# A change to a kernel

A Trainium2 kernel in raw Bass. Each change is traced through the code before it is run; then its result is given, and at the end why.

## The inputs

The reference program's inputs, by name, type and shape:

~~~text
x: float32 [16, 512, 512]
ctx_1024: float32 [16, 120, 512]
cond_1024: float32 [16, 512]
L0_xcond_Wq: float32 [512, 512]
L0_xcond_bq: float32 [512]
L0_xcond_Wkv: float32 [512, 1024]
L0_xcond_bkv: float32 [1024]
L0_xcond_Wp: float32 [512, 512]
L0_xcond_bp: float32 [512]
L0_xcond_Wss_q: float32 [512, 1024]
L0_xcond_bss_q: float32 [1024]
L0_xcond_Wss_kv: float32 [512, 1024]
L0_xcond_bss_kv: float32 [1024]
~~~

## The kernel

This version passes the check below. Parts that the changes do not touch are left out, as marked.

~~~python
import concourse.bass as bass
from concourse import mybir
from contextlib import ExitStack
def adaln_cross_attention_kernel(
    nc: bass.Bass,
    x: bass.AP,
    ctx_kv: bass.AP,
    cond: bass.AP,
    Wq: bass.AP,
    bq: bass.AP,
    Wkv: bass.AP,
    bkv: bass.AP,
# ... lines 13 to 19 left out
):
    f32, f32r = mybir.dt.float32, mybir.dt.float32r
    ALU, ACT, AX = mybir.AluOpType, mybir.ActivationFunctionType, mybir.AxisListType
    P = 128
    NB, L, D = x.shape
    KV = ctx_kv.shape[1]
    NH = 16
    DH = D // NH
    NC = D // P
    NT = L // P
    HG = P // DH
    EPS = 1e-5
    SCALE = float(DH) ** -0.5
    UNITS = NB * NC
    PAIR = 2 * NC
    GB = 4
# ... lines 36 to 41 stand in the diff
    X_AHEAD = XT_AHEAD + 2
    assert NC == NT == HG == 4 and 3 * DH == 96
    x_tiles = x.rearrange("b (t p) n -> (b t) p n", p=P)
    out_tiles = out.rearrange("b (t p) n -> (b t) p n", p=P)
    k_scratch = nc.dram_tensor("k_scratch", [NC, HG, 3 * DH, 1 + NB, KV], f32, kind="Internal").ap()[:, :, :, 1:, :]
    v_scratch = nc.dram_tensor("v_scratch", [NB, KV, D], f32, kind="Internal").ap()
    ctx = ExitStack()
    with ctx:
        def sb(name, shape, dt=f32, where=ctx):
            return where.enter_context(nc.sbuf_tensor(name, shape, dt))
        def sem(name):
            return ctx.enter_context(nc.semaphore(name))
        with ExitStack() as early:
            wss = [sb("wss_kv", [P, NC, 2 * D], f32, early), sb("wss_q", [P, NC, 2 * D], f32, early)]
# ... lines 56 to 59 left out
        stack = sb("stack", [P, 2, 2, HG, L], f32r)
        qT = sb("qT", [P, 2, 2, 2, L], f32r)
# ... lines 62 to 65 left out
        onorm = sb("onorm", [P, 2, L])
        rsum = sb("rsum", [P, L])
        xaff = sb("xaff", [P, 2, L])
        kst = sb("kst", [P, 2, HG, KV], f32r)
        kh = sb("kh", [P, 2, KV], f32r)
        kbd = sb("kbd", [P, 2, HG, KV], f32r)
        vt = sb("vt", [P, 2, D])
        bp_bc = sb("bp_bc", [P, D])
        ident = sb("ident", [P, P])
        ones = sb("ones", [P, DH])
        headmask = sb("headmask", [P, HG])
        minus_half = sb("minus_half", [P, 4])
# ... lines 78 to 84 stand in the diff
        bst = sb("bst", [P, 4, 6])
        mv = sb("mv", [P, 2, 4, 2])
        rstd = sb("rstd", [P, 2, 4])
        mneg = sb("mneg", [P, HG, NT], f32r)
        mT = sb("mT", [HG * NT, 2, P], f32r)
        def wk(hl, k):
# ... lines 91 to 110 stand in the diff
        s_ctx = sem("s_ctx_in")
# ... lines 112 to 125 stand in the diff
        s_store = [sem(f"s_y_stored{n}") for n in range(4)]
        s_kst = [sem("s_kst_in0"), sem("s_kst_in1")]
        s_kh = [sem("s_kh_in0"), sem("s_kh_in1")]
        s_v = [sem("s_v_in0"), sem("s_v_in1")]
        s_qst = [sem("s_qstack_in0"), sem("s_qstack_in1")]
        s_mst = [sem("s_mstack_in0"), sem("s_mstack_in1")]
        (u_qproj, u_qhi, u_qlo, u_kbd, u_smax, u_mneg, u_mt, u_mtc, u_st, u_exp, u_av, u_lnsum, u_rsum, u_rerr,
         u_onorm, u_ohi, u_olo, u_out, u_resb, u_y, u_xt, u_xaff, u_xlo) = (sem("u_" + n) for n in (
            "qproj qhi qlo kbd smax mneg mt mtcopied st exp av lnsum rsum rerr onorm outhi outlo out "
            "resbiased y xt xaff xlo").split())
# ... lines 136 to 143 stand in the diff
                self.static = isinstance(i, int)
            def has(self, d):
                return not self.static or 0 <= PAIR * self.i + self.k + d < UNITS
            def unit(self, d):
                return self.i * PAIR + (self.k + d)
            def batch(self, d):
# ... lines 150 to 152 left out
            def wait(self, eng, s, d, per=1, base=0):
                if not self.static:
                    eng.wait_ge(s, self.i * (PAIR * per) + ((self.k + d + 1) * per + base))
                    return
                n = min(PAIR * self.i + self.k + d + 1, UNITS)
                if n > 0:
                    eng.wait_ge(s, n * per + base)
            def wait_batch(self, eng, s, d, back=0):
# ... lines 161 to 166 left out
            def wait_units_of_batch(self, eng, s, d, back=0):
# ... lines 168 to 171 left out
                if n > 0:
                    eng.wait_ge(s, n)
            def wait_ring(self, eng, sems, d, dmas=1):
                m = len(sems)
                s = sems[(self.k + d) % m]
                if not self.static:
                    eng.wait_ge(s, self.i * (PAIR // m * 16 * dmas) + ((self.k + d) // m + 1) * 16 * dmas)
                    return
                n = (PAIR * self.i + self.k + d) // m + 1
                if n > 0:
                    eng.wait_ge(s, n * 16 * dmas)
            def wait_pair(self, eng, sems, d, dmas):
                m = (self.k + d) // 2
                n = PAIR // 4 * self.i + m // 2 + 1
                if not self.static or n > 0:
                    eng.wait_ge(sems[m % 2], n * (16 * dmas))
            def wait_batch_dma(self, eng, sems, d):
                bk = (self.k + d) // NC
                if not self.static:
# ... lines 191 to 198 stand in the diff
                    step(Step(i, k))
            for k in range(-1, PAIR + OUT_BEHIND):
                step(Step(NB // 2 - 1, k))
        @block.sync
        def _(sp):
            sp.dma_start(crow, cond).then_inc(s_cond, 16)
# ... lines 205 to 240 stand in the diff
                    if t.static and PAIR * t.i + t.k + d == 0:
                        sp.wait_ge(s_whi, 4)
                        sp.wait_ge(s_wlo, 4)
# ... lines 244 to 249 stand in the diff
                    sp.dma_start(vt[0:KV, par, :], v_scratch[bass.ds(t.batch(2), 1)].rearrange("a t n -> (a t) n"))\
                      .then_inc(s_v[par], 16)
                if t.has(2):
                    t.wait(sp, u_kbd, 0)
                    sp.dma_start(f(kh[:, t.k % 2, :]), k_scratch[t.chunk(2), :, 0:DH, bass.ds(t.batch(2), 1), :])\
                      .then_inc(s_kh[t.k % 2], 16)
                if t.has(1):
                    par = (t.k + 1) % 2
                    t.wait(sp, u_st, -1)
                    sp.dma_start(f(kst[0:3 * DH, par]),
                                 k_scratch[t.chunk(1), :, :, bass.ds(t.batch(1), 1), :]
                                 .rearrange("j r b n -> r j (b n)")).then_inc(s_kst[par], 16)
                q = Q_AHEAD
                if t.has(q) and (t.k + q) % 2:
                    par = ((t.k + q) // 2) % 2
                    t.wait(sp, u_qlo, q)
                    for s, hl in enumerate((HI, HI, LO)):
                        for j in range(HG):
                            sp.dma_start(f(stack[DH * s:DH * (s + 1), par, :, j, :]),
                                         f(qT[DH * j:DH * (j + 1), par, :, hl, :])).then_inc(s_qst[par], 16)
                if t.has(-OUT_BEHIND):
                    t.wait(sp, u_y, -OUT_BEHIND)
                    slot = (t.k - OUT_BEHIND) % 4
                    sp.dma_start(out_tiles[bass.ds(t.unit(-OUT_BEHIND), 1)].rearrange("a p n -> (a p) n"),
                                 xres[:, slot, :]).then_inc(s_store[slot], 16)
                if t.has(-3):
                    if not (t.static and PAIR * t.i + t.k - 3 < 4):
                        t.wait_ring(sp, s_store, -7)
# ... lines 278 to 284 stand in the diff
        def _(pool):
            gp = nc.gpsimd
            gp.memset(ident[:, :], 0.0).then_inc(s_ident, 1)
            pool.wait_ge(s_ident, 1)
            gp.affine_select(out=ident[:, :], in_=ident[:, :], compare_op=ALU.not_equal, fill=1.0, base=0,
                             pattern=[[-1, P]], channel_multiplier=1).then_inc(s_ident, 1)
            pool.wait_ge(s_ident, 2)
            gp.memset(headmask[:, :], 1.0).then_inc(s_mask, 1)
            pool.wait_ge(s_mask, 1)
            gp.affine_select(out=headmask[:, :], in_=headmask[:, :], compare_op=ALU.is_ge, fill=0.0, base=0,
                             pattern=[[-DH, HG]], channel_multiplier=1).then_inc(s_mask, 1)
            pool.wait_ge(s_mask, 2)
            gp.affine_select(out=headmask[:, :], in_=headmask[:, :], compare_op=ALU.is_ge, fill=0.0, base=DH - 1,
# ... lines 298 to 314 stand in the diff
                if t.has(1):
                    par = (t.k + 1) % 2
                    t.wait_ring(pool, s_kh, 1)
                    t.wait(pool, u_smax, -1)
                    gp.tensor_tensor(kbd[:, par],
                                     f(kh[:, par, :]).rearrange("p (a n) -> p a n", a=1).broadcast_to([P, HG, KV]),
                                     headmask[:, :].rearrange("p (j a) -> p j a", a=1).broadcast_to([P, HG, KV]),
                                     ALU.mult).then_inc(u_kbd, 1)
                w = XT_AHEAD - 1
                if t.has(w):
                    par, k = ((t.k + w) // NC) % 2, t.chunk(w)
                    t.wait(pool, u_xaff, w)
                    gp.tensor_tensor(xT[:, LO, par, k, :], xaff[:, (t.k + w) % 2, :], f(xT[:, HI, par, k, :]),
                                     ALU.subtract).then_inc(u_xlo, 1)
                if t.has(-2):
                    t.wait(pool, u_ohi, -2)
                    gp.tensor_tensor(outT[:, LO, (t.k - 2) % (2 * NC), :], onorm[:, t.k % 2, :],
                                     f(outT[:, HI, (t.k - 2) % (2 * NC), :]), ALU.subtract).then_inc(u_olo, 1)
                if t.has(XT_AHEAD + 1) and t.chunk(XT_AHEAD + 1) == 0:
                    par = ((t.k + XT_AHEAD + 1) // NC) % 2
                    t.wait_batch(pool, b_aggr, XT_AHEAD + 1)
                    gp.tensor_tensor(rstd[:, par, :], mv[:, par, :, 1], eps4[:, :], ALU.add).then_inc(b_vareps, 1)
                    t.wait_batch(pool, b_vareps, XT_AHEAD + 1)
                    gp.tensor_tensor(rstd[:, par, :], rstd[:, par, :], minus_half[:, :], ALU.pow).then_inc(b_rstd, 1)
                if t.has(-5):
                    slot = (t.k - 5) % 4
                    t.wait_ring(pool, s_xres, -5)
                    gp.tensor_tensor(xres[:, slot, :], xres[:, slot, :], bp_bc[:, :], ALU.add).then_inc(u_resb, 1)
            steps(pool, step)
        @block.scalar
        def _(act):
            sc = nc.scalar
            sc.preload_act_table_set("natural_log_exp_and_others")
# ... lines 348 to 373 stand in the diff
                    t.wait_pair(act, s_qst, q - 4, 3 * HG)
                    sc.activation(qT[:, ((t.k + q) // 2) % 2, t.k % 2, HI, :], pA[:, :], ACT.Identity,
                                  bias=vecs[:, 16 + t.chunk(q):17 + t.chunk(q)]).then_inc(u_qhi, 1)
                if t.has(-1):
                    t.wait(act, u_st, -1)
                    t.wait(act, u_av, -2)
                    sc.activation(probs[0:KV, :, :], S[0:KV, :, :], ACT.Exp, scale=SCALE).then_inc(u_exp, 1)
                if t.has(-2):
                    t.wait(act, u_onorm, -2)
                    t.wait(act, u_out, -7)
                    sc.activation(outT[:, HI, (t.k - 2) % (2 * NC), :], onorm[:, t.k % 2, :], ACT.Copy)\
                      .then_inc(u_ohi, 1)
                if t.has(0):
                    t.wait(act, u_mt, 0)
                    t.wait_ring(act, s_mst, -2)
                    sc.activation(mT[:, t.k % 2, :], pA[0:HG * NT, 0:P], ACT.Copy).then_inc(u_mtc, 1)
                    t.wait(act, u_mtc, 0)
                    t.wait(act, u_st, -2)
                    act.dma_start(f(stack[3 * DH:KS, (t.k // 2) % 2, t.k % 2]), f(mT[:, t.k % 2, :]))\
                      .then_inc(s_mst[t.k % 2], 16)
                if t.has(-1):
                    t.wait(act, u_av, -1)
                    t.wait(act, u_onorm, -2)
                    sc.activation(rsum[:, :], pD[:, :], ACT.Ln).then_inc(u_lnsum, 1)
                    t.wait(act, u_lnsum, -1)
                    sc.activation(rsum[:, :], rsum[:, :], ACT.Exp, scale=-1.0).then_inc(u_rsum, 1)
                w = XT_AHEAD
                if t.has(w):
                    par, k = ((t.k + w) // NC) % 2, t.chunk(w)
                    t.wait(act, u_xt, w)
                    t.wait_batch(act, b_aff, w)
                    t.wait_units_of_batch(act, u_qproj, w, back=2)
                    t.wait(act, u_xlo, w - 2)
                    for dst in (xT[:, HI, par, k, :], xaff[:, (t.k + w) % 2, :]):
                        last = sc.activation(dst, pB[:, :], ACT.Identity, bias=affb[:, par, NC + k:NC + k + 1],
                                             scale=affb[:, par, k:k + 1])
                    last.then_inc(u_xaff, 1)
            steps(act, step)
        @block.vector
        def _(dve):
            ve = nc.vector
            ve.memset(minus_half[:, :], -0.5)
# ... lines 416 to 421 stand in the diff
            dve.wait_ge(s_cexp, 1)
            ve.tensor_scalar(cexp, cexp, 1.0, None, ALU.add).then_inc(s_cden, 1)
            dve.wait_ge(s_cden, 1)
            ve.reciprocal(cexp, cexp).then_inc(s_crec, 1)
# ... lines 426 to 510 stand in the diff
                    t.wait(dve, u_mt, -1)
                    ve.tensor_reduce(out=mneg[:, :, :].rearrange("p j t -> p t j"),
                                     in_=S[:, :, 0:HG * KV].rearrange("p t (j n) -> p t j n", j=HG),
                                     axis=AX.X, op=ALU.max, negate=True).then_inc(u_mneg, 1)
                if t.has(-2):
# ... lines 516 to 518 left out
                    ve.tensor_tensor(rsum[:, :], pD[:, :], rsum[:, :], ALU.mult).then_inc(u_rerr, 1)
# ... lines 520 to 530 left out
                if t.has(d) and t.chunk(d) == 0:
                    par = ((t.k + d) // NC) % 2
                    t.wait_batch(dve, b_rstd, d)
                    t.wait(dve, u_xt, d - 1)
                    for tt in range(NT):
                        last = ve.tensor_scalar(h[:, tt, :], xin[:, tt, :], mv[:, par, tt, 0:1],
# ... lines 537 to 539 left out
                new_batch, par = t.has(d) and t.chunk(d) == 0, ((t.k + d) // NC) % 2
                if new_batch:
                    if t.static:
                        dve.wait_ge(s_x, 16 * ((PAIR * t.i + t.k + d) // NC + 1))
                    else:
                        dve.wait_ge(s_x, t.i * 32 + 16 * ((t.k + d) // NC + 1))
                    for tt in range(NT):
                        last = ve.bn_stats(bst[:, tt, :], xin[:, tt, :])
                    last.then_inc(b_stats, 1)
# ... lines 549 to 553 left out
                    for tt in range(NT):
                        last = ve.bn_aggr(mv[:, par, tt, :], bst[:, tt, :])
                    last.then_inc(b_aggr, 1)
                if t.has(-OUT_BEHIND):
                    slot = (t.k - OUT_BEHIND) % 4
# ... lines 559 to 565 stand in the diff
            pe.wait_ge(s_ident, 2)
            pe.wait_ge(s_const, 1)
            pe.wait_ge(s_silu, 1)
            for k in range(NC):
                te.transpose(pA[:, k * NB:(k + 1) * NB], csilu[:, k * P:(k + 1) * P], ident[0:NB, 0:NB])
# ... lines 571 to 620 stand in the diff
                    t.wait(pe, u_qhi, 0)
                    t.wait(pe, u_kbd, 0)
                    t.wait(pe, u_exp, -2)
                    for tt in range(NT):
                        last = te.matmul(S[:, tt, 0:HG * KV], qT[:, (t.k // 2) % 2, par, HI, tt * P:(tt + 1) * P],
                                         kbd[:, par].rearrange("p j n -> p (j n)"), start=True, stop=True)
                    last.then_inc(u_smax, 1)
                q = Q_AHEAD
                if t.has(q):
# ... lines 630 to 635 left out
                    if t.static and t.i == 0 and t.k == -q:
                        pe.wait_ge(s_kvout, NG * (NC + GB))
                    n = 0
                    for k in range(NC):
                        for wl, xl in PASSES:
                            last = te.matmul(pA[:, :], wq[:, wl, k, c * P:(c + 1) * P], xT[:, xl, bpar, k, :],
# ... lines 642 to 644 left out
                if t.has(-1):
                    par = (t.k - 1) % 2
# ... lines 647 to 650 left out
                    for j in range(HG):
                        last = te.matmul(S[0:KV, j, :], kst[0:KS, par, j, :], stack[0:KS, ((t.k - 1) // 2) % 2, par, j, :],
                                         start=True, stop=True)
                    last.then_inc(u_st, 1)
                if t.has(-OUT_BEHIND):
# ... lines 656 to 662 left out
                    for k in range(NC):
                        for xl, wl in PASSES:
                            last = te.matmul(pB[:, :], outT[:, xl, half + k, tt * P:(tt + 1) * P], wp[:, wl, k, :],
# ... lines 666 to 675 left out
                if t.has(-1):
# ... lines 677 to 683 left out
                    for j in range(HG):
                        last = te.matmul(pD[DH * j:DH * (j + 1), :], ones[0:KV, :], probs[0:KV, j, :],
                                         start=True, stop=True)
                    last.then_inc(u_av, 1)
                w = XT_AHEAD
                if t.has(w):
                    k = t.chunk(w)
                    if k == 0:
                        t.wait_batch(pe, b_h, w)
                    t.wait(pe, u_y, -OUT_BEHIND)
                    t.wait(pe, u_xaff, w - 1)
# ... lines 695 to 701 stand in the diff
def kernel(**inputs):
    import numpy as _np
    import concourse.bacc as _bacc
    from concourse import mybir as _mybir
    from concourse.bass_utils import run_bass_kernel_spmd as _run
# ... lines 707 to 717 left out
~~~

## The check

Each version is built for the chip and then run in the instruction-level simulator with its race detector on. The run must end, and the outputs must be finite and agree with the reference within bounds. A version can fail by a data race, a semaphore race, a deadlock, NaN or inf, wrong values, a read of memory that it has not written, or a refusal by the build. The simulator fills memory that was never written with NaN and refuses most reads of bytes that still belong to an earlier tile. The race detector takes semaphore waits and drains, with what follows from them, as order. Queue order serves between TensorE's matmuls and transposes, except in the row-tile case below; on another engine it does not order a compute instruction's write after an earlier compute instruction's read, whatever the distance. It also counts as data races, when nothing orders them, two engines on one PSUM bank and 32-partition quadrant, reads included; two matmuls from different row tiles of one tiling mode into one bank and quadrant; and two Pool instructions in which different Q7 cores both read or both write the same 16 partitions, the cores being counted from each operand's start partition. A wait on an engine's compute instruction covers its earlier compute instructions. Most reads of SBUF or PSUM bytes last written under another tensor's name are refused, padding included.

## Change 1, to the kernel above

~~~diff
--- before.py
+++ after.py
@@ -36,6 +36,8 @@
     NG = NB // GB
     GN = GB * KV
     KS = 3 * DH + 1
+    CT = 32
+    TN = 2 * D * CT // P
     Q_AHEAD, XT_AHEAD, OUT_BEHIND = 2, 7, 6
     HI, LO = 0, 1
     PASSES = ((HI, HI), (HI, LO), (LO, HI))
@@ -78,7 +80,7 @@
         eps4 = sb("eps4", [P, 4])
         vecrows = sb("vecrows", [24, P])
         vecs = sb("vecs", [P, 24])
-        csT = sb("csT", [P, NC, NB])
+        csT = sb("csT", [P, NC, CT])
         aff = [sb("aff_kv", [P, 2 * NC, NB]), sb("aff_q", [P, 2 * NC, NB])]
         one_zero = sb("one_zero", [P, 2 * NC])
         affb = sb("affb", [P, 2, 2 * NC])
@@ -91,20 +93,27 @@
             return outT[:, hl, k, :]
         def wv(hl, k):
             return outT[:, hl, NC + k, :]
-        def ctxT(hl, k):
-            return stack[:, 0, hl, k, 0:GN]
+        def ctxT(g, hl, k):
+            return stack[:, g % 2, hl, k, 0:GN]
+        def kout(c, hl):
+            return qT[:, c // 2, c % 2, hl, 0:GN]
         hctx, cin = probs[0:KV], xres[0:KV]
         staging = (xin, h)
         crow, cexp = vt[0:NB, 0, :], vt[0:NB, 1, :]
         csilu, bv_bc = xaff[0:NB, 0, :], rsum
         def f(ap):
             return ap.bitcast(f32)
+        table_rows = vt[:, 1, 0:TN]
         S = ctx.enter_context(nc.psum_tensor("S", [P, 4, 512], f32))
         pA = ctx.enter_context(nc.psum_tensor("pA", [P, 512], f32))
         pB = ctx.enter_context(nc.psum_tensor("pB", [P, 512], f32))
         pV = ctx.enter_context(nc.psum_tensor("pV", [P, 512], f32))
         pD = ctx.enter_context(nc.psum_tensor("pD", [P, 512], f32))
         KVB = (pA, pB, pV, pD)
+        def vbank(g, b):
+            return KVB[b][0:KV, :] if g < NG - 1 else S[0:KV, b, :]
+        table_bank = (pB[:, 0:TN], S[:, 0, 0:TN])
+        tableT_bank = (pV[:, 0:TN], S[:, 3, 0:TN])
         s_wss = [sem("s_wss_kv_in"), sem("s_wss_q_in")]
         s_cond, s_vecrows, s_bcast = sem("s_cond_in"), sem("s_vecrows_in"), sem("s_bcast_in")
         s_win = [sem(f"s_weight_in{n}") for n in range(4)]
@@ -112,14 +121,14 @@
         s_const, s_ident, s_mask = sem("s_const"), sem("s_ident"), sem("s_mask")
         s_cexp, s_cden, s_crec, s_silu = sem("s_cexp"), sem("s_cden"), sem("s_crec"), sem("s_silu")
         s_early, s_earlyc = sem("s_early_transposed"), sem("s_early_copied")
-        s_ss, s_ssb, s_aff = sem("s_ss"), sem("s_ss_biased"), sem("s_aff")
+        s_ss, s_ssc, s_sst, s_ssb = sem("s_ss"), sem("s_ss_copied"), sem("s_ss_transposed"), sem("s_ss_biased")
         s_whi, s_wlo = sem("s_weight_hi"), sem("s_weight_lo")
         s_cst, s_cag, s_cve, s_crs = sem("s_ctx_stats"), sem("s_ctx_aggr"), sem("s_ctx_vareps"), sem("s_ctx_rstd")
         s_hctx = sem("s_ctx_normalised")
         s_ct, s_ctm, s_ctb, s_cthi, s_ctlo = (sem("s_ctxT"), sem("s_ctxT_scaled"), sem("s_ctxT_biased"),
                                               sem("s_ctxT_hi"), sem("s_ctxT_lo"))
         s_kv, s_kvout, s_khi = sem("s_kv_product"), sem("s_kv_evacuated"), sem("s_k_hi")
-        s_kst_out = [sem("s_k_stored0"), sem("s_k_stored1")]
+        s_kst_out = [sem(f"s_k_stored{c}") for c in range(NC)]
         s_v_out = [sem("s_v_stored0"), sem("s_v_stored1")]
         s_x = sem("s_x_in")
         s_xres = [sem(f"s_xres_in{n}") for n in range(4)]
@@ -136,8 +145,7 @@
         b_stats, b_aggr, b_vareps, b_rstd, b_h, b_aff = (sem("b_" + n) for n in
                                                          "stats aggr vareps rstd h aff".split())
         block = ctx.enter_context(nc.Block())
-        def is_first(g):
-            return isinstance(g, int) and g == 0
+        XT0 = -XT_AHEAD
         class Step:
             def __init__(self, i, k):
                 self.i, self.k = i, k
@@ -191,8 +199,8 @@
                     eng.wait_ge(sems[bk % 2], self.i * 16 + (bk // 2 + 1) * 16)
                     return
                 eng.wait_ge(sems[bk % 2], ((2 * self.i + bk) // 2 + 1) * 16)
-        def steps(eng, step):
-            for k in range(-X_AHEAD, PAIR - 1):
+        def steps(eng, step, first=-X_AHEAD):
+            for k in range(first, PAIR - 1):
                 step(Step(0, k))
             with eng.Fori(1, NB // 2 - 1) as i:
                 for k in range(-1, PAIR - 1):
@@ -205,36 +213,20 @@
             for row, src in ((0, bss_kv), (8, bss_q), (16, bq), (20, bkv[0:D])):
                 n = src.shape[0] // P
                 sp.dma_start(vecrows[row:row + n, :], src.rearrange("(a n) -> a n", n=P)).then_inc(s_vecrows, 16)
+            sp.dma_start(cin, ctx_kv[0:GB].rearrange("b t n -> t b n")).then_inc(s_ctx, 16)
             sp.dma_start(wss[0][:, :, :], Wss_kv.rearrange("(k p) n -> p k n", p=P)).then_inc(s_wss[0], 16)
-            sp.dma_start(cin, ctx_kv[0:GB].rearrange("b t n -> t b n")).then_inc(s_ctx, 16)
             weights = [Wkv[:, 0:D], Wkv[:, D:2 * D], Wq, Wp]
             for n in range(2):
                 sp.dma_start(staging[n][:, :, :], weights[n].rearrange("(k p) n -> p k n", p=P)).then_inc(s_win[n], 16)
-            sp.dma_start(wss[1][:, :, :], Wss_q.rearrange("(k p) n -> p k n", p=P)).then_inc(s_wss[1], 16)
-            sp.dma_start(bp_bc[:, :], bp.rearrange("(a n) -> a n", a=1).broadcast_to([P, D])).then_inc(s_bcast, 16)
             sp.dma_start(bv_bc[:, :], bkv[D:2 * D].rearrange("(a n) -> a n", a=1).broadcast_to([P, D])).then_inc(s_bcast, 16)
+            sp.wait_ge(s_hctx, 1)
+            sp.dma_start(cin, ctx_kv[GB:2 * GB].rearrange("b t n -> t b n")).then_inc(s_ctx, 16)
             for n in range(2, 4):
                 sp.wait_ge(s_whi, n - 1)
                 sp.wait_ge(s_wlo, n - 1)
                 sp.dma_start(staging[n - 2][:, :, :], weights[n].rearrange("(k p) n -> p k n", p=P)).then_inc(s_win[n], 16)
-            def store_group(g):
-                for c in range(NC):
-                    sp.wait_ge(s_kvout, g * (NC + GB) + (c + 1))
-                    for s, hl in enumerate((HI, LO, HI)):
-                        sp.dma_start(k_scratch[c, :, DH * s:DH * (s + 1), bass.ds(g * GB, GB), :], f(qT[:, 0, c % 2, hl, 0:GN]))\
-                          .then_inc(s_kst_out[c % 2], 16)
-                for b in range(GB):
-                    sp.wait_ge(s_kvout, g * (NC + GB) + (NC + b + 1))
-                    sp.dma_start(v_scratch[bass.ds(g * GB + b, 1)].rearrange("a t n -> (a t) n"), onorm[0:KV, b % 2, :])\
-                      .then_inc(s_v_out[b % 2], 16)
-            with sp.Fori(0, NG - 1) as g:
-                sp.wait_ge(s_hctx, g + 1)
-                sp.dma_start(cin, ctx_kv[bass.ds(g * GB + GB, GB)].rearrange("b t n -> t b n")).then_inc(s_ctx, 16)
-                store_group(g)
-            store_group(NG - 1)
-            for par in range(2):
-                sp.wait_ge(s_kst_out[par], 16 * 3 * NG * NC // 2)
-                sp.wait_ge(s_v_out[par], 16 * NG * GB // 2)
+            sp.dma_start(wss[1][:, :, :], Wss_q.rearrange("(k p) n -> p k n", p=P)).then_inc(s_wss[1], 16)
+            sp.dma_start(bp_bc[:, :], bp.rearrange("(a n) -> a n", a=1).broadcast_to([P, D])).then_inc(s_bcast, 16)
             def step(t):
                 d = X_AHEAD
                 if t.chunk(d) == 0 and t.has(d):
@@ -244,6 +236,11 @@
                     t.wait_batch(sp, b_h, d, back=1)
                     sp.dma_start(xin[:, :, :], x[bass.ds(t.batch(d), 1)].rearrange("a (t p) n -> p (a t) n", p=P))\
                       .then_inc(s_x, 16)
+                if t.static and PAIR * t.i + t.k + 2 == 0:
+                    for c in range(NC):
+                        sp.wait_ge(s_kst_out[c], 16 * 3 * NG)
+                    for par in range(2):
+                        sp.wait_ge(s_v_out[par], 16 * NG * GB // 2)
                 if t.chunk(2) == 0 and t.has(2):
                     t.wait_units_of_batch(sp, u_av, 2, back=2)
                     par = ((t.k + 2) // NC) % 2
@@ -278,7 +275,23 @@
                     slot = (t.k - 3) % 4
                     sp.dma_start(xres[:, slot, :],
                                  x_tiles[bass.ds(t.unit(-3), 1)].rearrange("a p n -> (a p) n")).then_inc(s_xres[slot], 16)
-            steps(sp, step)
+            for g in range(NG):
+                if g == NG - 1:
+                    step(Step(0, -X_AHEAD))
+                for c in range(NC):
+                    sp.wait_ge(s_kvout, g * (NC + GB) + (c + 1))
+                    for s, hl in enumerate((HI, LO, HI)):
+                        sp.dma_start(k_scratch[c, :, DH * s:DH * (s + 1), g * GB:(g + 1) * GB, :], f(kout(c, hl)))\
+                          .then_inc(s_kst_out[c], 16)
+                if g + 2 < NG:
+                    sp.wait_ge(s_hctx, g + 2)
+                    sp.dma_start(cin, ctx_kv[(g + 2) * GB:(g + 3) * GB].rearrange("b t n -> t b n")).then_inc(s_ctx, 16)
+                for b in range(GB):
+                    sp.wait_ge(s_kvout, g * (NC + GB) + (NC + b + 1))
+                    sp.dma_start(v_scratch[g * GB + b], onorm[0:KV, b % 2, :]).then_inc(s_v_out[b % 2], 16)
+                    if g == NG - 1:
+                        step(Step(0, XT0 + b))
+            steps(sp, step, XT0 + GB)
             for s in s_store:
                 sp.wait_ge(s, 16 * UNITS // 4)
         @block.gpsimd
@@ -298,17 +311,14 @@
                              pattern=[[DH, HG]], channel_multiplier=-1).then_inc(s_mask, 1)
             pool.wait_ge(s_mask, 3)
             pool.wait_ge(s_const, 1)
-            pool.wait_ge(s_ssb, 1)
-            gp.tensor_scalar(aff[0][:, 0:NC, :], aff[0][:, 0:NC, :], 1.0, None, ALU.add).then_inc(s_aff, 1)
-            pool.wait_ge(s_aff, 1)
-            with pool.Fori(0, NG) as g:
+            for g in range(NG):
                 pool.wait_ge(s_cag, g + 1)
                 gp.tensor_tensor(rstd[0:KV, 0, :], mv[0:KV, 0, :, 1], eps4[0:KV, :], ALU.add).then_inc(s_cve, 1)
                 pool.wait_ge(s_cve, g + 1)
                 gp.tensor_tensor(rstd[0:KV, 0, :], rstd[0:KV, 0, :], minus_half[0:KV, :], ALU.pow).then_inc(s_crs, 1)
                 for k in range(NC):
                     pool.wait_ge(s_cthi, g * NC + (k + 1))
-                    gp.tensor_tensor(ctxT(LO, k), xaff[:, k % 2, 0:GN], f(ctxT(HI, k)), ALU.subtract)\
+                    gp.tensor_tensor(ctxT(g, LO, k), xaff[:, k % 2, 0:GN], f(ctxT(g, HI, k)), ALU.subtract)\
                       .then_inc(s_ctlo, 1)
             pool.wait_ge(s_bcast, 32)
             def step(t):
@@ -348,26 +358,41 @@
             act.wait_ge(s_cond, 16)
             sc.activation(cexp, crow, ACT.Exp, scale=-1.0).then_inc(s_cexp, 1)
             weights = [outT[:, HI, 0:NC], outT[:, HI, NC:2 * NC], wq[:, HI], wp[:, HI]]
-            for n, hi in enumerate(weights):
+            def table_copy(n):
+                act.wait_ge(s_ss, n + 1)
+                sc.activation(table_rows, table_bank[n], ACT.Copy).then_inc(s_ssc, 1)
+            def weight_hi(n):
                 act.wait_ge(s_win[n], 16)
-                sc.activation(hi, staging[n % 2][:, :, :], ACT.Copy).then_inc(s_whi, 1)
-            def group(g):
+                sc.activation(weights[n], staging[n % 2][:, :, :], ACT.Copy).then_inc(s_whi, 1)
+            def ctx_hi(g):
                 for k in range(NC):
                     act.wait_ge(s_ctb, g * NC + (k + 1))
-                    if k == 0 and not is_first(g):
-                        act.wait_ge(s_kv, g * (NC + GB))
-                    sc.activation(ctxT(HI, k), xaff[:, k % 2, 0:GN], ACT.Copy).then_inc(s_cthi, 1)
+                    if k == 0 and g >= 2:
+                        act.wait_ge(s_kv, (g - 1) * (NC + GB))
+                    sc.activation(ctxT(g, HI, k), xaff[:, k % 2, 0:GN], ACT.Copy).then_inc(s_cthi, 1)
+            table_copy(0)
+            weight_hi(0)
+            ctx_hi(0)
+            weight_hi(1)
+            for g in range(NG):
                 for c in range(NC):
                     act.wait_ge(s_kv, g * (NC + GB) + (c + 1))
-                    if c >= 2 or not is_first(g):
-                        act.wait_ge(s_kst_out[c % 2], g * 96 + (c // 2) * 48)
-                    sc.activation(qT[:, 0, c % 2, HI, 0:GN], KVB[c][:, 0:GN], ACT.Identity, bias=vecs[:, 20 + c:21 + c])\
+                    if g > 0:
+                        act.wait_ge(s_kst_out[c], g * 48)
+                    sc.activation(kout(c, HI), KVB[c][:, 0:GN], ACT.Identity, bias=vecs[:, 20 + c:21 + c])\
                       .then_inc(s_khi, 1)
-            group(0)
-            with act.Fori(1, NG) as g:
-                group(g)
+                    if g == NG - 2 and c == 1:
+                        table_copy(1)
+                if g + 1 < NG:
+                    ctx_hi(g + 1)
+                if g == 0:
+                    weight_hi(2)
+                    weight_hi(3)
             def step(t):
                 q = Q_AHEAD
+                if t.static and PAIR * t.i + t.k + q == 0:
+                    for c in range(NC):
+                        act.wait_ge(s_kst_out[c], 16 * 3 * NG)
                 if t.has(q):
                     t.wait(act, u_qproj, q)
                     t.wait(act, u_smax, q - 4)
@@ -416,6 +441,7 @@
             ve.memset(eps4[:, :], EPS)
             ve.memset(one_zero[:, 0:NC], 1.0)
             ve.memset(one_zero[:, NC:2 * NC], 0.0)
+            ve.memset(csT[:, :, :], 0.0)
             for par in range(2):
                 ve.memset(f(kst[3 * DH:KS, par]), 1.0)
             ve.memset(ones[:, :], 1.0).then_inc(s_const, 1)
@@ -426,85 +452,60 @@
             dve.wait_ge(s_crec, 1)
             ve.tensor_tensor(csilu, crow, cexp, ALU.mult).then_inc(s_silu, 1)
             dve.wait_ge(s_early, 1)
-            ve.tensor_copy(csT[:, :, :], pA[:, 0:NC * NB].rearrange("p (k b) -> p k b", k=NC))
-            ve.tensor_copy(vecs[:, :], pA[:, 256:256 + 24]).then_inc(s_earlyc, 1)
+            ve.tensor_copy(csT[:, :, 0:NB], pA[:, 0:NC * NB].rearrange("p (k b) -> p k b", k=NC))
+            ve.tensor_scalar(vecs[:, 0:NC], pA[:, 256:256 + NC], 1.0, None, ALU.add)
+            ve.tensor_copy(vecs[:, NC:], pA[:, 256 + NC:256 + 24]).then_inc(s_earlyc, 1)
             lo = [outT[:, LO, 0:NC], outT[:, LO, NC:2 * NC], wq[:, LO], wp[:, LO]]
             hi = [outT[:, HI, 0:NC], outT[:, HI, NC:2 * NC], wq[:, HI], wp[:, HI]]
             def split_weight(n):
                 dve.wait_ge(s_whi, n + 1)
                 ve.tensor_tensor(lo[n], staging[n % 2][:, :, :], f(hi[n]), ALU.subtract).then_inc(s_wlo, 1)
-            split_weight(0)
-            split_weight(1)
-            dve.wait_ge(s_earlyc, 1)
-            for n in range(2):
-                dve.wait_ge(s_ss, n + 1)
-                ve.tensor_tensor(aff[n][:, :, :], (pB, pV)[n][:, 0:2 * NC * NB].rearrange("p (m b) -> p m b", b=NB),
-                                 vecs[:, 8 * n:8 * n + 8].rearrange("p (m a) -> p m a", a=1)
-                                 .broadcast_to([P, 2 * NC, NB]), ALU.add).then_inc(s_ssb, 1)
-            split_weight(2)
-            split_weight(3)
-            dve.wait_ge(s_bcast, 32)
+            def table(n):
+                dve.wait_ge(s_sst, n + 1)
+                for i in range(2):
+                    last = ve.tensor_tensor(aff[n][:, i:2 * NC:2, :],
+                                            tableT_bank[n][:, i * P:(i + 1) * P].rearrange("p (j b) -> p j b", b=CT)[:, :, 0:NB],
+                                            vecs[:, 8 * n + i:8 * n + 8:2].rearrange("p (m a) -> p m a", a=1)
+                                            .broadcast_to([P, NC, NB]), ALU.add)
+                last.then_inc(s_ssb, 1)
             def ctx_stats(g):
                 dve.wait_ge(s_ctx, g * 16 + 16)
                 for b in range(GB):
                     last = ve.bn_stats(bst[0:KV, b, :], cin[:, b, :])
                 last.then_inc(s_cst, 1)
-            def ctx_aggr():
+                dve.wait_ge(s_cst, g + 1)
                 for b in range(GB):
                     last = ve.bn_aggr(mv[0:KV, 0, b, :], bst[0:KV, b, :])
                 last.then_inc(s_cag, 1)
             def ctx_normalise(g):
                 dve.wait_ge(s_crs, g + 1)
-                if not is_first(g):
+                if g > 0:
                     dve.wait_ge(s_ct, g * NC)
                 for b in range(GB):
                     last = ve.tensor_scalar(hctx[:, b, :], cin[:, b, :], mv[0:KV, 0, b, 0:1], rstd[0:KV, 0, b:b + 1],
                                             ALU.subtract, ALU.mult)
                 last.then_inc(s_hctx, 1)
-            def ctx_scale(g):
-                for k in range(NC):
-                    dve.wait_ge(s_ct, g * NC + (k + 1))
-                    if k >= 2:
-                        dve.wait_ge(s_ctlo, g * NC + (k - 1))
-                    scale, bias = (aff[0][:, m, bass.ds(g * GB, GB)].rearrange("p (b a) -> p b a", a=1)
-                                   .broadcast_to([P, GB, KV]) for m in (k, NC + k))
-                    t3 = xaff[:, k % 2, 0:GN].rearrange("p (b t) -> p b t", b=GB)
-                    ve.tensor_tensor(t3, S[:, k, 0:GN].rearrange("p (b t) -> p b t", b=GB), scale, ALU.mult)\
-                      .then_inc(s_ctm, 1)
-                    dve.wait_ge(s_ctm, g * NC + (k + 1))
-                    ve.tensor_tensor(t3, t3, bias, ALU.add).then_inc(s_ctb, 1)
-            def k_lo(g):
-                for c in range(NC):
-                    dve.wait_ge(s_khi, g * NC + (c + 1))
-                    ve.scalar_tensor_tensor(out=qT[:, 0, c % 2, LO, 0:GN], in0=KVB[c][:, 0:GN],
-                                            scalar=vecs[:, 20 + c:21 + c], in1=f(qT[:, 0, c % 2, HI, 0:GN]),
-                                            op0=ALU.add, op1=ALU.subtract).then_inc(s_kvout, 1)
-            def v_out(g):
-                for b in range(GB):
-                    dve.wait_ge(s_kv, g * (NC + GB) + (NC + b + 1))
-                    if b >= 2 or not is_first(g):
-                        dve.wait_ge(s_v_out[b % 2], g * 32 + (b // 2) * 16)
-                    ve.tensor_tensor(onorm[0:KV, b % 2, :], KVB[b][0:KV, :], bv_bc[0:KV, :], ALU.add)\
-                      .then_inc(s_kvout, 1)
-            ctx_stats(0)
-            dve.wait_ge(s_cst, 1)
-            ctx_aggr()
-            ctx_normalise(0)
-            dve.wait_ge(s_aff, 1)
-            def group(g):
-                ctx_scale(g)
-                ctx_stats(g + 1)
-                dve.wait_ge(s_cst, g + 2)
-                k_lo(g)
-                ctx_aggr()
-                ctx_normalise(g + 1)
-                v_out(g)
-            group(0)
-            with dve.Fori(1, NG - 1) as g:
-                group(g)
-            ctx_scale(NG - 1)
-            k_lo(NG - 1)
-            v_out(NG - 1)
+            def ctx_scale(g, k):
+                n = g * NC + k
+                dve.wait_ge(s_ct, n + 1)
+                if n >= 2:
+                    dve.wait_ge(s_ctlo, n - 1)
+                scale, bias = (aff[0][:, m, g * GB:(g + 1) * GB].rearrange("p (b a) -> p b a", a=1)
+                               .broadcast_to([P, GB, KV]) for m in (k, NC + k))
+                t3 = xaff[:, k % 2, 0:GN].rearrange("p (b t) -> p b t", b=GB)
+                ve.tensor_tensor(t3, S[:, k, 0:GN].rearrange("p (b t) -> p b t", b=GB), scale, ALU.mult)\
+                  .then_inc(s_ctm, 1)
+                dve.wait_ge(s_ctm, n + 1)
+                ve.tensor_tensor(t3, t3, bias, ALU.add).then_inc(s_ctb, 1)
+            def k_lo(g, c):
+                dve.wait_ge(s_khi, g * NC + (c + 1))
+                ve.scalar_tensor_tensor(out=kout(c, LO), in0=KVB[c][:, 0:GN], scalar=vecs[:, 20 + c:21 + c],
+                                        in1=f(kout(c, HI)), op0=ALU.add, op1=ALU.subtract).then_inc(s_kvout, 1)
+            def v_out(g, b):
+                dve.wait_ge(s_kv, g * (NC + GB) + (NC + b + 1))
+                if g * GB + b >= 2:
+                    dve.wait_ge(s_v_out[b % 2], g * 32 + (b // 2) * 16)
+                ve.tensor_tensor(onorm[0:KV, b % 2, :], vbank(g, b), bv_bc[0:KV, :], ALU.add).then_inc(s_kvout, 1)
             def step(t):
                 if t.has(0):
                     t.wait(dve, u_smax, 0)
@@ -559,7 +560,47 @@
                     t.wait(dve, u_out, -OUT_BEHIND)
                     t.wait(dve, u_resb, -OUT_BEHIND)
                     ve.tensor_tensor(xres[:, slot, :], pB[:, :], xres[:, slot, :], ALU.add).then_inc(u_y, 1)
-            steps(dve, step)
+            ctx_stats(0)
+            ctx_normalise(0)
+            table(0)
+            dve.wait_ge(s_ssb, 1)
+            ctx_scale(0, 0)
+            ctx_scale(0, 1)
+            split_weight(0)
+            ctx_scale(0, 2)
+            ctx_scale(0, 3)
+            split_weight(1)
+            dve.wait_ge(s_bcast, 16)
+            for g in range(NG):
+                if g + 1 < NG:
+                    if g > 0:
+                        k_lo(g, 0)
+                        k_lo(g, 1)
+                    ctx_stats(g + 1)
+                    if g == 0:
+                        k_lo(g, 0)
+                        k_lo(g, 1)
+                    k_lo(g, 2)
+                    ctx_normalise(g + 1)
+                    k_lo(g, 3)
+                    if g == NG - 2:
+                        table(1)
+                    for k in range(NC):
+                        ctx_scale(g + 1, k)
+                        v_out(g, k)
+                else:
+                    k_lo(g, 0)
+                    k_lo(g, 1)
+                    step(Step(0, XT0 - 1))
+                    k_lo(g, 2)
+                    k_lo(g, 3)
+                    for b in range(GB):
+                        step(Step(0, XT0 + b))
+                        v_out(g, b)
+                if g == 0:
+                    split_weight(2)
+                    split_weight(3)
+            steps(dve, step, XT0 + GB)
         @block.tensor
         def _(pe):
             te = nc.tensor
@@ -571,50 +612,54 @@
             pe.wait_ge(s_vecrows, 64)
             te.transpose(pA[:, 256:256 + 24], vecrows[:, :], ident[0:24, 0:24]).then_inc(s_early, 1)
             pe.wait_ge(s_earlyc, 1)
-            for n in range(2):
+            def table(n):
                 pe.wait_ge(s_wss[n], 16)
-                for m in range(2 * NC):
-                    for k in range(NC):
-                        last = te.matmul((pB, pV)[n][:, m * NB:(m + 1) * NB], wss[n][:, k, m * P:(m + 1) * P],
-                                         csT[:, k, :], start=(k == 0), stop=(k == NC - 1))
+                for k in range(NC):
+                    for j in range(P // CT):
+                        last = te.matmul(table_bank[n][CT * j:CT * (j + 1), :], csT[:, k, :],
+                                         wss[n][:, k, TN * j:TN * (j + 1)], start=(k == 0), stop=(k == NC - 1))
                 last.then_inc(s_ss, 1)
-            pe.wait_ge(s_ssb, 2)
-            def group(g):
+            def table_transposed(n):
+                pe.wait_ge(s_ssc, n + 1)
+                for i in range(TN // P):
+                    last = te.transpose(tableT_bank[n][:, i * P:(i + 1) * P], table_rows[:, i * P:(i + 1) * P], ident[:, :])
+                last.then_inc(s_sst, 1)
+            def ctx_transposed(g):
+                pe.wait_ge(s_hctx, g + 1)
                 for k in range(NC):
-                    if k == 0:
-                        pe.wait_ge(s_hctx, g + 1)
-                    if not is_first(g):
-                        pe.wait_ge(s_ctm, g * NC + k)
+                    if g > 0:
+                        pe.wait_ge(s_ctm, (g - 1) * NC + (k + 1))
+                    if g == NG - 1 and k == NC - 1:
+                        pe.wait_ge(s_ssb, 2)
                     for b in range(GB):
                         last = te.transpose(S[:, k, b * KV:(b + 1) * KV], hctx[:, b, k * P:(k + 1) * P],
                                             ident[0:KV, 0:KV])
                     last.then_inc(s_ct, 1)
-                pe.wait_ge(s_wlo, 2)
-                for c in range(NC):
-                    if not is_first(g):
-                        pe.wait_ge(s_kvout, g * (NC + GB))
-                    n = 0
-                    for k in range(NC):
-                        if c == 0:
-                            pe.wait_ge(s_ctlo, g * NC + (k + 1))
-                        for wl, xl in PASSES:
-                            last = te.matmul(KVB[c][:, 0:GN], wk(wl, k)[:, c * P:(c + 1) * P], ctxT(xl, k),
-                                             start=(n == 0), stop=(n == 3 * NC - 1))
-                            n += 1
-                    last.then_inc(s_kv, 1)
-                for b in range(GB):
-                    pe.wait_ge(s_kvout, g * (NC + GB) + (b + 1))
-                    n = 0
-                    for k in range(NC):
-                        for xl, wl in PASSES:
-                            last = te.matmul(KVB[b][0:KV, :], ctxT(xl, k)[:, b * KV:(b + 1) * KV], wv(wl, k),
-                                             start=(n == 0), stop=(n == 3 * NC - 1))
-                            n += 1
-                    last.then_inc(s_kv, 1)
-            group(0)
-            with pe.Fori(1, NG) as g:
-                group(g)
-            pe.wait_ge(s_wlo, 4)
+            def k_product(g, c):
+                if g == 0:
+                    pe.wait_ge(s_wlo, 1)
+                else:
+                    pe.wait_ge(s_kvout, (g - 1) * (NC + GB) + (NC + c + 1))
+                n = 0
+                for k in range(NC):
+                    if c == 0:
+                        pe.wait_ge(s_ctlo, g * NC + (k + 1))
+                    for wl, xl in PASSES:
+                        last = te.matmul(KVB[c][:, 0:GN], wk(wl, k)[:, c * P:(c + 1) * P], ctxT(g, xl, k),
+                                         start=(n == 0), stop=(n == 3 * NC - 1))
+                        n += 1
+                last.then_inc(s_kv, 1)
+            def v_product(g, b):
+                if g == 0:
+                    pe.wait_ge(s_wlo, 2)
+                pe.wait_ge(s_kvout, g * (NC + GB) + (b + 1))
+                n = 0
+                for k in range(NC):
+                    for xl, wl in PASSES:
+                        last = te.matmul(vbank(g, b), ctxT(g, xl, k)[:, b * KV:(b + 1) * KV], wv(wl, k),
+                                         start=(n == 0), stop=(n == 3 * NC - 1))
+                        n += 1
+                last.then_inc(s_kv, 1)
             def step(t):
                 if t.has(0):
                     par = t.k % 2
@@ -695,7 +740,26 @@
                     for tt in range(NT):
                         last = te.transpose(pB[:, tt * P:(tt + 1) * P], h[:, tt, k * P:(k + 1) * P], ident[:, :])
                     last.then_inc(u_xt, 1)
-            steps(pe, step)
+            table(0)
+            ctx_transposed(0)
+            table_transposed(0)
+            for g in range(NG):
+                for c in range(NC):
+                    k_product(g, c)
+                    if g == NG - 2 and c == 1:
+                        table(1)
+                if g == NG - 2:
+                    table_transposed(1)
+                if g + 1 < NG:
+                    ctx_transposed(g + 1)
+                for b in range(GB):
+                    v_product(g, b)
+                    if g == NG - 1:
+                        if b == 0:
+                            pe.wait_ge(s_kvout, g * (NC + GB) + NC)
+                        step(Step(0, XT0 + b))
+            pe.wait_ge(s_wlo, 4)
+            steps(pe, step, XT0 + GB)
 _INS = ["x", "ctx_1024", "cond_1024", "L0_xcond_Wq", "L0_xcond_bq", "L0_xcond_Wkv", "L0_xcond_bkv", "L0_xcond_Wp",
         "L0_xcond_bp", "L0_xcond_Wss_q", "L0_xcond_bss_q", "L0_xcond_Wss_kv", "L0_xcond_bss_kv"]
 _OUT = ((16, 512, 512), "float32")
~~~

### Trace

1. Hunks in order.
 - Constants: `CT = 32`, `TN = 256`. `csT` widens to `[P, NC, 32]`.
 - `ctxT(g, ..)` alternates halves of `stack`, `kout(c, ..)` spreads over `qT`, and `table_rows` sits in `vt[:, 1]`.
 - `vbank` moves the last group's V product to `S`. The table banks are pB/pV, then S banks 0 and 3.
 - Semaphores: `s_ssc` and `s_sst` are new, and there is one `s_kst_out` per chunk.
 - SP: DMA order changes, groups unroll, first steps are interleaved, and store waits move into `step`.
 - Pool: the +1 on `aff[0]` goes.
 - ACT: table copies and the new group order.
 - DVE: zeroed `csT`, +1 folded into `vecs`, `table`, reordered groups, and the `s_bcast` wait drops from 32 to 16.
 - PE: tables by 32-column tiles, transposes, split group functions.

2. Table layout. `table_bank[n][CT*j:CT*(j+1), :]` takes `csT[:, k, :]` (K=128, M=32) against 256 columns of `wss`, for j = 0..3. With k outermost, four accumulation groups are open in one bank, each in its own quadrant. The Trainium skill's page on PSUM says `first_mm` clears per bank and quadrant written, and that groups in different quadrants are independent. Row 32j+b then holds feature 256j+c. After the transpose, column 128i+32j+b holds feature block 2j+i, which is what `aff[n][:, i:2*NC:2, :]` and `vecs[:, 8*n+i:8*n+8:2]` select. Values agree, and the +1 covers blocks 0..3 of table 0 only.

3. Are all rows of `table_rows` written? `csT` columns 16..31 come from the memset. The later copy into columns 0..15 follows `s_early`, which PE raises after `s_const`, so the two writes are ordered. The ACT copy covers 128 partitions by 256 columns. `cexp` shares `vt[:, 1]`. Its last reader is `csilu`, and PE waits for `s_silu` before anything that leads to `s_ss`.

4. Removed `dve.wait_ge(s_earlyc, 1)`: `table(0)` waits for `s_sst`, which PE raises after its own `s_earlyc` wait. `aff[0]` is read after `dve.wait_ge(s_ssb, 1)`. The removed `s_aff` has no remaining producer or waiter in the printed lines.

5. Banks for group 0. pB is read by `table_copy(0)`, and PE waits for `s_ssc` before going on. pV is read by DVE `table(0)`; `k_product(0, 0)` waits for `s_ctlo` up to 4, and those follow `s_ssb`. pA's early data is covered by `s_earlyc`.

6. Middle trip, g=1. `k_product(1, c)` waits for `s_kvout` 4+c+1, which is `v_out(0, c)`. `ctx_hi(2)` reuses stack half 0 after `s_kv` 8, when group 0's V products are done. `kout(c)` is reused after `s_kst_out[c]` 48, the full count of three DMAs. `ctx_scale(2, k)` needs `s_ct`, and PE runs `ctx_transposed(2)` before the V products. `v_out(1, 0)` waits for `s_v_out[0]` 32, both stores of group 0.

7. Group 2 with `table(1)`. Bank S0 was last read by `ctx_scale(2, 0)`, and `k_product(2, 0)` waited for `s_ctlo` 12. ACT reads S0 after `s_ss` 2. PE writes S3 after `s_ssc` 2, then S0 again in `ctx_transposed(3)`. The rewrite of S3 waits for `s_ssb` 2. DVE reaches `table(1)` after `k_lo(2, 3)`, which of PE's work needs only what PE has already issued. No cycle appears.

8. Does `wss[1]`, now read at g=2, alias a buffer written earlier? The `wss` tensors belong to `early` (32 KiB together), and later allocations may reuse their bytes. Group 1 now writes `stack` half 1. Lines 56 to 59, allocated between, are left out, so whether `stack` or another tensor lands there cannot be determined. No fault can rest on it.

9. Context loads. Load 1 waits for `s_hctx` 1, load 2 for 2, load 3 for 3, and each normalisation lies behind the preceding load's full `s_ctx`. So waits of 16, 32, 48, 64 each have one possible meaning. `mv` and `bst` reuse sits behind these and `s_crs`.

10. Last group. V products use S[0:KV, b], whose transposed data was consumed before `s_ctlo` 16. PE waits for `s_kvout` 28 before the first step's transposes into pB. DVE starts with step -8, then -7..-4 beside `v_out(3, b)`. SP runs -9 and then -7..-4; step -8 has chunk 1 and unit 1 for the x load, so no load is due. PE's step -6 needs `u_xaff` from ACT, which has reached its own steps by then. The first score write into S waits for `u_kbd`, which leads back to SP's `s_v_out` waits at k=-2. The chain closes.

11. The bias broadcast. SP issues `bv_bc` with `.then_inc(s_bcast, 16)`. After `s_hctx` 1, `s_whi` 2 and `s_wlo` 2 it issues `bp_bc`, also with `.then_inc(s_bcast, 16)`. DVE now has `dve.wait_ge(s_bcast, 16)`, placed after `split_weight(1)`. Is `bv_bc` complete before `bp_bc` starts? SP never waits on `s_bcast`. `s_wlo` 2 is raised by `split_weight(1)`, before DVE looks at `s_bcast`, and the other SP waits follow from context and weight loads only. Both DMAs may therefore be in flight when DVE waits.

12. The Trainium skill's DMA page says the engines that a DMA uses finish independently and each adds its own count, and that two in-flight DMAs on one semaphore can let a wait pass before the first has landed; completion is not FIFO per issuing engine. So 16 can be made of, say, 12 counts of `bv_bc` and 4 of `bp_bc`. `v_out(0, 0)` reads `bv_bc`, and no other wait covers it. The old wait for 32 was the total, so it had one meaning; 16 has several.

13. Correction to a possible reading of step 11: `bp_bc` sits late in SP's program, but after `s_wlo` 2 only two DMA issues precede it. Nothing makes it follow DVE's wait. Pool's `s_bcast` 32 remains sound, being the full total.

14. Other shared semaphores. `s_vecrows` is waited at its total of 64. `s_v_out` waits have their next store behind `s_kvout`, which follows the wait. `s_kst_out[c]` likewise has the next group's stores behind ACT's wait. Only `s_bcast` lacks such a chain.

15. Weighing. Values, banks and group order hold in the printed lines. The unseen allocation in step 8 is a residual risk. The partial wait on `s_bcast` is unordered with the second DMA's increments on every schedule, so a semaphore race is the expected first report. The remaining doubt is whether the detector takes increments from one SP queue as ordered.

Verdict before the run: it fails with a semaphore race (chance of passing: 27 in 100).

### Result

The version failed with a semaphore race.

~~~text
SemaphoreRace: SP (I-71) increments semaphore 104:s_bcast_in from 16 to 32 and is not ordered after DVE (I-1918)'s wait for it >= 16, which can be met by SP (I-61) (incremented it to 16) and also by this update: on hardware the wait may pass after either.
~~~

## Trying a fix

Steps 11 and 12 found this fault: I-61 is the `bv_bc` load, taking `s_bcast` (semaphore 104) to 16, I-71 the `bp_bc` load, taking it to 32, and I-1918 the lowered DVE wait. A repair can count the loads apart; Pool's wait has to follow `bp_bc`.

~~~diff
--- before.py
+++ after.py
@@ -117,4 +117,5 @@
         s_wss = [sem("s_wss_kv_in"), sem("s_wss_q_in")]
         s_cond, s_vecrows, s_bcast = sem("s_cond_in"), sem("s_vecrows_in"), sem("s_bcast_in")
+        s_bp = sem("s_bp_in")
         s_win = [sem(f"s_weight_in{n}") for n in range(4)]
         s_ctx = sem("s_ctx_in")
@@ -227,5 +228,5 @@
                 sp.dma_start(staging[n - 2][:, :, :], weights[n].rearrange("(k p) n -> p k n", p=P)).then_inc(s_win[n], 16)
             sp.dma_start(wss[1][:, :, :], Wss_q.rearrange("(k p) n -> p k n", p=P)).then_inc(s_wss[1], 16)
-            sp.dma_start(bp_bc[:, :], bp.rearrange("(a n) -> a n", a=1).broadcast_to([P, D])).then_inc(s_bcast, 16)
+            sp.dma_start(bp_bc[:, :], bp.rearrange("(a n) -> a n", a=1).broadcast_to([P, D])).then_inc(s_bp, 16)
             def step(t):
                 d = X_AHEAD
@@ -321,5 +322,5 @@
                     gp.tensor_tensor(ctxT(g, LO, k), xaff[:, k % 2, 0:GN], f(ctxT(g, HI, k)), ALU.subtract)\
                       .then_inc(s_ctlo, 1)
-            pool.wait_ge(s_bcast, 32)
+            pool.wait_ge(s_bp, 16)
             def step(t):
                 if t.has(1):
~~~

Each semaphore now receives one DMA's 16, so DVE's wait can only mean that `bv_bc` has landed, and Pool's that `bp_bc` has. Pool's printed code reads only `bp_bc` of the two. No wait cycle is added, and one more semaphore should fit. The remaining risk is a fault that the first report hid, above all in the early buffers' reused bytes, whose allocation is partly left out. The printed order of banks and stores appears closed. Chance of passing: 79 in 100.

The patched version passed the check.

The run confirms that counting the two loads apart ends the race and that no further fault shows in the simulator; the patched version was not run on a chip. The patch cures the fault: 16 on `s_bcast` can now come only from the `bv_bc` load. It adds no wait, keeps the lowered DVE wait, and gives up one more semaphore. No other printed place needs the same mending.

## Why change 1 failed

The message says that DVE's wait for 16 can be met by I-61 and also by I-71, whose increment is not ordered after the wait. That increment is not ordered after I-61's increments either; order after them would also have made the wait safe. The Trainium skill's DMA page gives the ground: the engines that a DMA uses add their counts independently, so with both loads in flight a count of 16 does not say that `bv_bc` has landed. Before the change, DVE and Pool both waited for 32, the total of both loads, which has one meaning. A chip is exposed too: by that page, DVE could read parts of `bv_bc` not yet landed (not run).

The trace in hindsight. Steps 11 and 12 decided it, and step 13 rightly counts two DMA issues between the `s_wlo` 2 wait and `bp_bc`. The word "only" in step 11 goes too far: `s_whi` also follows `table_copy(0)`, and with it the loads of `cond` and `vecrows`. None of these is the `bv_bc` load, so the step's conclusion stands. The result settles step 15's doubt: the detector does not take one SP queue as ordering the two loads' increments. Step 8 rested on left-out lines 56 to 59. The PE and DVE parts of step 10 also rest on partly hidden step bodies. The patched version passed and touches only this semaphore's use, so neither residual doubt became a failure in the simulator.

To carry over. When a wait takes less than the total of a semaphore that several DMAs increment, check that each DMA it does not count is ordered after the wait, or after the increments that the wait counts. If it is ordered after neither, the count does not say which DMA has landed.
